# A change to a kernel

A Trainium2 kernel in Tile for eight cores. Each change is traced through the code before it is run; then its result is given, and at the end why.

## The inputs

From the reference program:

~~~python
kernel_name = 'mk_adj_resnorm_d1_adj_r2_5a28fe'
_drawn_inputs = setup_float32
def setup_float32(seed: int=0):
    np.random.seed(seed)
    _w = jnp.asarray
    def _rec_inputs():
        import jax
        import jax.numpy as jnp
        _gk = jax.random.key(0)
        x = 7.22e-05 + 1 * jax.random.normal(jax.random.fold_in(_gk, 1), (128, 128, 512), jnp.float32)
        _a = jax.random.bernoulli(jax.random.fold_in(_gk, 2), 0.125, (128, 128, 128))
        _a = jnp.logical_or(_a, jnp.swapaxes(_a, -1, -2))
        _a = jnp.logical_or(_a, jnp.eye(128, dtype=bool))
        _af = _a.astype(jnp.float32)
        _af = _af * jax.random.uniform(jax.random.fold_in(_gk, 3), (128, 128, 128), jnp.float32, 0.05, 4.42607)
        adj = _af
        return (x, adj)
    x, adj = _rec_inputs()
    def _L0_gnn_setup():
        import jax, jax.numpy as jnp
        import numpy as np
        NUM_HEADS = 16
        key = jax.random.key(0)
        ks = jax.random.split(key, 7)
        B, N, D = (16, 256, 512)
        return {'x': jax.random.normal(ks[0], (B, N, D), dtype=jnp.float32), 'spatial_encoding': jax.random.normal(ks[1], (B, N, N), dtype=jnp.float32), 'edge_encoding': jax.random.normal(ks[2], (B, N, N), dtype=jnp.float32), 'Wq': jax.random.normal(ks[3], (D, D), dtype=jnp.float32) * D ** (-0.5), 'Wk': jax.random.normal(ks[4], (D, D), dtype=jnp.float32) * D ** (-0.5), 'Wv': jax.random.normal(ks[5], (D, D), dtype=jnp.float32) * D ** (-0.5), 'Wo': jax.random.normal(ks[6], (D, D), dtype=jnp.float32) * D ** (-0.5)}
    _L0_gnn_all = _L0_gnn_setup()
    _L0_gnn_in = {k: v for k, v in _L0_gnn_all.items() if k in ('Wq', 'Wk', 'Wv', 'Wo')}
    del _L0_gnn_all
    return {'x': x, 'adj': adj, 'L0_gnn_Wq': _L0_gnn_in['Wq'], 'L0_gnn_Wk': _L0_gnn_in['Wk'], 'L0_gnn_Wv': _L0_gnn_in['Wv'], 'L0_gnn_Wo': _L0_gnn_in['Wo']}
def setup_float32(seed=0):
    import zlib
    import numpy as np
    out = dict(_drawn_inputs(seed))
    spreads = {}
    factors = {}
    for name, (base, spread) in spreads.items():
        noise = np.random.default_rng([zlib.crc32(name.encode()), seed]).standard_normal(out[name].shape)
        drawn = base * np.exp(spread * noise) if base else spread * noise
        out[name] = jnp.asarray(drawn.astype(out[name].dtype))
    for name, factor in factors.items():
        out[name] = (out[name] * factor).astype(out[name].dtype)
    return out
def setup_inputs():
    return {k: jnp.asarray(v).astype(jnp.bfloat16) for k, v in setup_float32(0).items()}
~~~

## The kernel

This version passes the check below.

~~~python
from concourse import mybir, bass
from concourse.masks import make_identity
from concourse.libnrt import PhysicalAddress, get_dma_mask_from_physical, logical_to_physical_core_id
ACT = mybir.ActivationFunctionType
ALU = mybir.AluOpType
BF = mybir.dt.bfloat16
F32 = mybir.dt.float32
POOL, SP = mybir.EngineType.Pool, mybir.EngineType.SP
NB, N, D, H, HD = 16, 128, 512, 16, 32
GB = 4
BIG = 1e30
def input_shard_spec():
    return {
        "x": (("core_a", "core_b", "hbm"), None, None),
        "adj": (("core_a", "core_b", "hbm"), None, None),
    }
def kernel(tc, ins, outs):
    nc = tc.nc
    out = outs[0]
    recv = nc.dram_tensor("recv_y", [8, NB, N, D], BF)
    with (
        tc.sbuf_pool(name="const", bufs=1) as const,
        tc.sbuf_pool(name="work", bufs=2) as work,
        tc.sbuf_pool(name="small", bufs=3) as small,
        tc.psum_pool(name="ps", bufs=1) as ps,
    ):
        w_raw = {}
        for i, k in enumerate(("q", "k", "v", "o")):
            w_raw[k] = const.tile([128, 4, D], BF, name=f"w_{k}")
        x_sb = const.tile([128, NB, D], BF, name="x_sb")
        adj = const.tile([128, NB, N], BF, name="adj")
        def load_w(k, eng):
            eng.dma_start(out=w_raw[k][:], in_=ins[f"L0_gnn_W{k}"].rearrange("(c p) d -> p c d", p=128))
        def load_x(g, eng):
            eng.dma_start(
                out=x_sb[:, g * GB:(g + 1) * GB, :],
                in_=ins["x"][g * GB:(g + 1) * GB].rearrange("b n d -> n b d"),
            )
        load_w("q", nc.sync)
        load_x(0, nc.sync)
        load_w("k", nc.sync)
        load_w("v", nc.sync)
        nc.sync.dma_start(out=adj[:], in_=ins["adj"].rearrange("b n m -> n b m"))
        load_w("o", nc.sync)
        for g in range(1, NB // GB):
            load_x(g, nc.sync)
        idf = const.tile([128, 128], F32, name="idf")
        make_identity(nc, idf[:])
        idb = const.tile([128, 128], BF, name="idb")
        nc.vector.tensor_copy(idb[:], idf[:])
        def psw(shape, dt, name):
            return ps.tile(shape, dt, name=name, tag="w", bufs=4)
        wt = {}
        def transpose_w(k):
            wt[k] = const.tile([128, 4, D], BF, name=f"wt_{k}")
            for half in range(2):
                p = psw([128, 2, D], BF, "wtp")
                for kk in range(2):
                    for c in range(4):
                        dk = 2 * half + kk
                        nc.tensor.transpose(p[:, kk, c * 128:(c + 1) * 128], w_raw[k][:, c, dk * 128:(dk + 1) * 128], idb[:])
                nc.vector.tensor_copy(wt[k][:, 2 * half:2 * half + 2, :], p[:])
        groups = {}
        def start_group(g):
            xT = work.tile([128, 4, GB * N], BF, name="xT")
            for half in range(2):
                p = psw([128, 2, GB * N], BF, "xtp")
                for kk in range(2):
                    for b in range(GB):
                        dk = 2 * half + kk
                        nc.tensor.transpose(p[:, kk, b * N:(b + 1) * N], x_sb[:, g * GB + b, dk * 128:(dk + 1) * 128], idb[:])
                nc.vector.tensor_copy(xT[:, 2 * half:2 * half + 2, :], p[:])
            qT = work.tile([128, 4, GB * N], BF, name="qT")
            kT = work.tile([128, 4, GB * N], BF, name="kT")
            v = work.tile([128, GB, H, HD + 1], BF, name="v")
            nc.gpsimd.memset(v[:, :, :, HD:HD + 1], 1.0)
            groups[g] = (xT, qT, kT, v)
        def project_qk(g, name, c):
            xT, qT, kT, v = groups[g]
            p = psw([128, GB * N], F32, "pp")
            for dk in range(4):
                nc.tensor.matmul(p[:], lhsT=wt[name][:, dk, c * 128:(c + 1) * 128], rhs=xT[:, dk, :], start=dk == 0, stop=dk == 3)
            if name == "q":
                nc.scalar.mul(qT[:, c, :], p[:], 0.5 * D ** -0.5)
            else:
                nc.scalar.copy(kT[:, c, :], p[:])
        def project_v(g, b):
            xT, qT, kT, v = groups[g]
            p = psw([128, D], F32, "pp")
            for dk in range(4):
                nc.tensor.matmul(p[:], lhsT=xT[:, dk, b * N:(b + 1) * N], rhs=wt["v"][:, dk, :], start=dk == 0, stop=dk == 3)
            nc.scalar.copy(v[:, b, :, 0:HD], p[:].rearrange("p (h d) -> p h d", h=H))
        mhalf = const.tile([128, 1], F32, name="mhalf")
        nc.gpsimd.memset(mhalf[:], -0.5)
        ys, state = [], {}
        def head(s):
            return 4 * (s % 4) + s // 4
        def core(b):
            g, i = divmod(b, GB)
            xT, qT, kT, v = groups[g]
            cols = slice(i * N, (i + 1) * N)
            S = [ps.tile([128, 4, N], F32, name=f"S{j}", tag=f"S{j}") for j in range(4)]
            for c in range(4):
                for j in range(4):
                    r = slice(32 * j, 32 * j + 32)
                    nc.tensor.matmul(S[j][:, c, :], lhsT=qT[r, c, cols], rhs=kT[r, c, cols], start=True, stop=True, tile_position=(32 * j, 0))
            nm = small.tile([128, H], F32, name="nm")
            P = work.tile([128, H, N], BF, name="P")
            for half in range(2):
                na = work.tile([128, 8, N], F32, name="na")
                for s in range(8):
                    j, c = divmod(8 * half + s, 4)
                    nc.vector.tensor_tensor_reduce(out=na[:, s, :], in0=S[j][:, c, :], in1=adj[:, b, :], scale=-2.0, scalar=3e38, op0=ALU.add, op1=ALU.min, accum_out=nm[:, 4 * j + c:4 * j + c + 1])
                hs = slice(8 * half, 8 * half + 8)
                nc.gpsimd.tensor_tensor(na[:], na[:], nm[:, hs].unsqueeze(2).to_broadcast([128, 8, N]), op=ALU.subtract)
                nc.scalar.activation(P[:, hs, :], na[:], ACT.Exp, scale=-1.0)
            zb = small.tile([128, H], F32, name="zb")
            nc.gpsimd.tensor_scalar(zb[:], nm[:], 0.0, BIG, op0=ALU.is_equal, op1=ALU.mult)
            state[b] = (P, zb)
        def tail(b):
            g, i = divmod(b, GB)
            xT, qT, kT, v = groups[g]
            P, zb = state.pop(b)
            PT = work.tile([128, H, N], BF, name="PT")
            o_sb = work.tile([128, H, HD], BF, name="o_sb")
            for half in range(2):
                p = psw([128, 8, N], BF, "ptp")
                for s in range(8):
                    nc.tensor.transpose(p[:, s, :], P[:, 8 * half + s, :], idb[:])
                nc.vector.tensor_copy(PT[:, 8 * half:8 * half + 8, :], p[:])
            ov = o_sb[:].rearrange("p (c j) d -> p j c d", j=4)
            for half in range(2):
                po = psw([128, 8, HD + 1], F32, "po")
                for s in range(8):
                    nc.tensor.matmul(po[:, s, :], lhsT=PT[:, 8 * half + s, :], rhs=v[:, i, head(8 * half + s), :], start=True, stop=True)
                t = small.tile([128, 8], F32, name="t")
                den = small.tile([128, 8], F32, name="den")
                sums = po[:, :, HD]
                nc.vector.scalar_tensor_tensor(t[:], sums, -127.998, zb[:, 8 * half:8 * half + 8], op0=ALU.add, op1=ALU.mult)
                nc.vector.tensor_tensor(den[:], t[:], sums, op=ALU.max)
                nc.vector.reciprocal(den[:], den[:])
                nc.vector.tensor_tensor(
                    ov[:, 2 * half:2 * half + 2], po[:, :, 0:HD].rearrange("p (j c) d -> p j c d", j=2),
                    den[:].rearrange("p (j c) -> p j c", j=2).unsqueeze(3).to_broadcast([128, 2, 4, HD]), op=ALU.mult)
            pt = psw([128, 4, N], BF, "otp")
            of = o_sb[:].rearrange("p h d -> p (h d)")
            for c in range(4):
                nc.tensor.transpose(pt[:, c, :], of[:, c * 128:(c + 1) * 128], idb[:])
            oT = work.tile([128, 4, N], BF, name="oT")
            nc.scalar.copy(oT[:], pt[:])
            py = psw([128, D], F32, "py")
            nc.tensor.matmul(py[:], lhsT=idb[:], rhs=x_sb[:, b, :], start=True, stop=False)
            for c in range(4):
                nc.tensor.matmul(py[:], lhsT=oT[:, c, :], rhs=wt["o"][:, c, :], start=False, stop=c == 3)
            st = small.tile([128, 6], F32, name="st")
            nc.vector.bn_stats(st[:], py[:])
            mv = small.tile([128, 2], F32, name="mv")
            nc.vector.bn_aggr(mv[:], st[:])
            rs = small.tile([128, 3], F32, name="rs")
            nc.gpsimd.tensor_scalar(rs[:, 0:1], mv[:, 1:2], 1e-5, 0.0, op0=ALU.add, op1=ALU.max)
            nc.gpsimd.tensor_tensor(rs[:, 1:2], rs[:, 0:1], mhalf[:], op=ALU.pow)
            nc.gpsimd.tensor_scalar(rs[:, 2:3], mv[:, 0:1], -1.0, rs[:, 1:2], op0=ALU.mult, op1=ALU.mult)
            y = const.tile([128, D], BF, name=f"y{b}")
            nc.scalar.activation(y[:], py[:], ACT.Identity, bias=rs[:, 2:3], scale=rs[:, 1:2])
            ys.append(y)
        def send(cc, bs):
            for arm in tc.SwitchCoreId([POOL, SP], n=256):
                rank = arm.logical % 8
                root = logical_to_physical_core_id(arm.logical - rank, arm.node_id_4)
                if rank == 0:
                    if bs[0] == 0:
                        cc.wait_entry_barrier(synchronizes=[recv[:]])
                    total = sum(bin(get_dma_mask_from_physical(logical_to_physical_core_id(arm.logical + r, arm.node_id_4), root)).count("1") for r in range(1, 8))
                    for b in bs:
                        nc.sync.dma_start(out=out[b], in_=ys[b][:])
                        cc.wait_inc(cc.sems[b], total, acquire=[recv[:, b]])
                        nc.sync.dma_start(
                            out=out[:].rearrange("(r b) n d -> b r (n d)", b=NB)[b, 1:8].rearrange("r (q e) -> q r e", q=16),
                            in_=recv[:, b].rearrange("r n d -> r (n d)")[1:8].rearrange("r (q e) -> q r e", q=16),
                        )
                else:
                    pa = PhysicalAddress.from_phys(root, node_id=arm.node_id_4)
                    mask = get_dma_mask_from_physical(int(arm) % 128, root)
                    for b in bs:
                        cc.remote_dma(recv[rank, b], ys[b][:], remote_sem=cc.sems[b], pid=pa.pnc, routing_id=pa.rid, dma_engine_mask=mask)
        transpose_w("q")
        start_group(0)
        for c in range(4):
            project_qk(0, "q", c)
        transpose_w("k")
        for c in range(4):
            project_qk(0, "k", c)
        with tc.collective(replica_groups=[list(range(8))], shared_outs=[recv[:]], sems=NB) as cc:
            for b in range(NB):
                g, i = divmod(b, GB)
                core(b)
                if b == 0:
                    transpose_w("v")
                    for k in range(GB):
                        project_v(0, k)
                    transpose_w("o")
                if b > 0:
                    tail(b - 1)
                if g + 1 < NB // GB:
                    if i == 0:
                        start_group(g + 1)
                    project_qk(g + 1, "q", i)
                    project_qk(g + 1, "k", i)
                    project_v(g + 1, i)
                if b > 1:
                    send(cc, [b - 2])
            tail(NB - 1)
            send(cc, [NB - 2, NB - 1])
~~~

## The check

Each version is built for the chip and then run in the instruction-level simulator with its race detector on. The run must end, and the outputs must be finite and agree with the reference within bounds. A version can fail by a data race, a semaphore race, a deadlock, NaN or inf, wrong values, a read of memory that it has not written, or a refusal by the build. The simulator fills memory that was never written with NaN and refuses most reads of bytes that still belong to an earlier tile. Tile gives a tile its slot at its first write; tiles of one tag take their slots in the order in which the code first writes them, while other ready work may be reordered; a deadlock over slots is found when the kernel is built.

## Change 1, to the kernel above

~~~diff
--- before.py
+++ after.py
@@ -49,37 +49,46 @@
         idb = const.tile([128, 128], BF, name="idb")
         nc.vector.tensor_copy(idb[:], idf[:])
         def psw(shape, dt, name):
-            return ps.tile(shape, dt, name=name, tag="w", bufs=4)
+            return ps.tile(shape, dt, name=name, tag="w", bufs=3)
         wt = {}
-        def transpose_w(k):
-            wt[k] = const.tile([128, 4, D], BF, name=f"wt_{k}")
-            for half in range(2):
+        def transpose_w(k, half):
+            if half == 0:
+                wt[k] = const.tile([128, 4, D], BF, name=f"wt_{k}")
+            if True:
                 p = psw([128, 2, D], BF, "wtp")
                 for kk in range(2):
                     for c in range(4):
                         dk = 2 * half + kk
                         nc.tensor.transpose(p[:, kk, c * 128:(c + 1) * 128], w_raw[k][:, c, dk * 128:(dk + 1) * 128], idb[:])
-                nc.vector.tensor_copy(wt[k][:, 2 * half:2 * half + 2, :], p[:])
+                (nc.vector.tensor_copy if half else nc.scalar.copy)(wt[k][:, 2 * half:2 * half + 2, :], p[:])
         groups = {}
-        def start_group(g):
+        v_tiles = [const.tile([128, GB, H, HD + 1], BF, name=f"v{k}") for k in range(3)]
+        for v in v_tiles:
+            nc.gpsimd.memset(v[:, :, :, HD:HD + 1], 1.0)
+        def alloc_group(g):
             xT = work.tile([128, 4, GB * N], BF, name="xT")
-            for half in range(2):
-                p = psw([128, 2, GB * N], BF, "xtp")
-                for kk in range(2):
-                    for b in range(GB):
-                        dk = 2 * half + kk
-                        nc.tensor.transpose(p[:, kk, b * N:(b + 1) * N], x_sb[:, g * GB + b, dk * 128:(dk + 1) * 128], idb[:])
-                nc.vector.tensor_copy(xT[:, 2 * half:2 * half + 2, :], p[:])
             qT = work.tile([128, 4, GB * N], BF, name="qT")
             kT = work.tile([128, 4, GB * N], BF, name="kT")
-            v = work.tile([128, GB, H, HD + 1], BF, name="v")
-            nc.gpsimd.memset(v[:, :, :, HD:HD + 1], 1.0)
+            v = v_tiles[g % 3]
             groups[g] = (xT, qT, kT, v)
+        def x_transpose(g, half):
+            if half == 0:
+                alloc_group(g)
+            xT = groups[g][0]
+            p = psw([128, 2, GB * N], BF, "xtp")
+            for kk in range(2):
+                for b in range(GB):
+                    dk = 2 * half + kk
+                    nc.tensor.transpose(p[:, kk, b * N:(b + 1) * N], x_sb[:, g * GB + b, dk * 128:(dk + 1) * 128], idb[:])
+            (nc.vector.tensor_copy if half else nc.scalar.copy)(xT[:, 2 * half:2 * half + 2, :], p[:])
         def project_qk(g, name, c):
             xT, qT, kT, v = groups[g]
             p = psw([128, GB * N], F32, "pp")
             for dk in range(4):
                 nc.tensor.matmul(p[:], lhsT=wt[name][:, dk, c * 128:(c + 1) * 128], rhs=xT[:, dk, :], start=dk == 0, stop=dk == 3)
+            return p
+        def evict_qk(g, name, c, p):
+            xT, qT, kT, v = groups[g]
             if name == "q":
                 nc.scalar.mul(qT[:, c, :], p[:], 0.5 * D ** -0.5)
             else:
@@ -89,80 +98,98 @@
             p = psw([128, D], F32, "pp")
             for dk in range(4):
                 nc.tensor.matmul(p[:], lhsT=xT[:, dk, b * N:(b + 1) * N], rhs=wt["v"][:, dk, :], start=dk == 0, stop=dk == 3)
+            return p
+        def evict_v(g, b, p):
+            v = groups[g][3]
             nc.scalar.copy(v[:, b, :, 0:HD], p[:].rearrange("p (h d) -> p h d", h=H))
         mhalf = const.tile([128, 1], F32, name="mhalf")
         nc.gpsimd.memset(mhalf[:], -0.5)
-        ys, state = [], {}
+        ys = {}
         def head(s):
             return 4 * (s % 4) + s // 4
-        def core(b):
-            g, i = divmod(b, GB)
-            xT, qT, kT, v = groups[g]
-            cols = slice(i * N, (i + 1) * N)
-            S = [ps.tile([128, 4, N], F32, name=f"S{j}", tag=f"S{j}") for j in range(4)]
-            for c in range(4):
-                for j in range(4):
-                    r = slice(32 * j, 32 * j + 32)
-                    nc.tensor.matmul(S[j][:, c, :], lhsT=qT[r, c, cols], rhs=kT[r, c, cols], start=True, stop=True, tile_position=(32 * j, 0))
-            nm = small.tile([128, H], F32, name="nm")
-            P = work.tile([128, H, N], BF, name="P")
-            for half in range(2):
-                na = work.tile([128, 8, N], F32, name="na")
+        class Batch:
+            def __init__(self, b):
+                self.b = b
+                self.g, self.i = divmod(b, GB)
+            def scores(self):
+                xT, qT, kT, v = groups[self.g]
+                cols = slice(self.i * N, (self.i + 1) * N)
+                self.S = [ps.tile([128, 4, N], F32, name=f"S{j}", tag=f"S{j}") for j in range(4)]
+                for c in range(4):
+                    for j in range(4):
+                        r = slice(32 * j, 32 * j + 32)
+                        nc.tensor.matmul(self.S[j][:, c, :], lhsT=qT[r, c, cols], rhs=kT[r, c, cols], start=True, stop=True, tile_position=(32 * j, 0))
+                self.nm = small.tile([128, H], F32, name="nm")
+                self.P = work.tile([128, H, N], BF, name="P")
+                self.na = [None, None]
+            def bias_max(self, j):
+                if j % 2 == 0:
+                    self.na[j // 2] = work.tile([128, 8, N], F32, name=f"na{j // 2}")
+                na = self.na[j // 2]
+                for c in range(4):
+                    nc.vector.tensor_tensor_reduce(out=na[:, 4 * (j % 2) + c, :], in0=self.S[j][:, c, :], in1=adj[:, self.b, :], scale=-2.0, scalar=3e38, op0=ALU.add, op1=ALU.min, accum_out=self.nm[:, 4 * j + c:4 * j + c + 1])
+            def shift(self, half, eng=None):
+                na = self.na[half]
+                (eng or nc.gpsimd).tensor_tensor(na[:], na[:], self.nm[:, 8 * half:8 * half + 8].unsqueeze(2).to_broadcast([128, 8, N]), op=ALU.subtract)
+            def expo(self, half):
+                nc.scalar.activation(self.P[:, 8 * half:8 * half + 8, :], self.na[half][:], ACT.Exp, scale=-1.0)
+            def zero_rows(self):
+                self.zb = small.tile([128, H], F32, name="zb")
+                nc.gpsimd.tensor_scalar(self.zb[:], self.nm[:], 0.0, BIG, op0=ALU.is_equal, op1=ALU.mult)
+            def p_transpose(self, half):
+                if half == 0:
+                    self.PT = work.tile([128, H, N], BF, name="PT")
+                    self.o_sb = work.tile([128, H, HD], BF, name="o_sb")
+                    self.po = [None, None]
+                p = self.pt = psw([128, 8, N], BF, "ptp")
                 for s in range(8):
-                    j, c = divmod(8 * half + s, 4)
-                    nc.vector.tensor_tensor_reduce(out=na[:, s, :], in0=S[j][:, c, :], in1=adj[:, b, :], scale=-2.0, scalar=3e38, op0=ALU.add, op1=ALU.min, accum_out=nm[:, 4 * j + c:4 * j + c + 1])
-                hs = slice(8 * half, 8 * half + 8)
-                nc.gpsimd.tensor_tensor(na[:], na[:], nm[:, hs].unsqueeze(2).to_broadcast([128, 8, N]), op=ALU.subtract)
-                nc.scalar.activation(P[:, hs, :], na[:], ACT.Exp, scale=-1.0)
-            zb = small.tile([128, H], F32, name="zb")
-            nc.gpsimd.tensor_scalar(zb[:], nm[:], 0.0, BIG, op0=ALU.is_equal, op1=ALU.mult)
-            state[b] = (P, zb)
-        def tail(b):
-            g, i = divmod(b, GB)
-            xT, qT, kT, v = groups[g]
-            P, zb = state.pop(b)
-            PT = work.tile([128, H, N], BF, name="PT")
-            o_sb = work.tile([128, H, HD], BF, name="o_sb")
-            for half in range(2):
-                p = psw([128, 8, N], BF, "ptp")
+                    nc.tensor.transpose(p[:, s, :], self.P[:, 8 * half + s, :], idb[:])
+            def p_evict(self, half, copy):
+                copy(self.PT[:, 8 * half:8 * half + 8, :], self.pt[:])
+            def pv(self, half):
+                v = groups[self.g][3]
+                po = self.po[half] = psw([128, 8, HD + 1], F32, "po")
                 for s in range(8):
-                    nc.tensor.transpose(p[:, s, :], P[:, 8 * half + s, :], idb[:])
-                nc.vector.tensor_copy(PT[:, 8 * half:8 * half + 8, :], p[:])
-            ov = o_sb[:].rearrange("p (c j) d -> p j c d", j=4)
-            for half in range(2):
-                po = psw([128, 8, HD + 1], F32, "po")
-                for s in range(8):
-                    nc.tensor.matmul(po[:, s, :], lhsT=PT[:, 8 * half + s, :], rhs=v[:, i, head(8 * half + s), :], start=True, stop=True)
+                    nc.tensor.matmul(po[:, s, :], lhsT=self.PT[:, 8 * half + s, :], rhs=v[:, self.i, head(8 * half + s), :], start=True, stop=True)
+            def normalize(self, half):
+                po = self.po[half]
+                ov = self.o_sb[:].rearrange("p (c j) d -> p j c d", j=4)
                 t = small.tile([128, 8], F32, name="t")
                 den = small.tile([128, 8], F32, name="den")
                 sums = po[:, :, HD]
-                nc.vector.scalar_tensor_tensor(t[:], sums, -127.998, zb[:, 8 * half:8 * half + 8], op0=ALU.add, op1=ALU.mult)
+                nc.vector.scalar_tensor_tensor(t[:], sums, -127.998, self.zb[:, 8 * half:8 * half + 8], op0=ALU.add, op1=ALU.mult)
                 nc.vector.tensor_tensor(den[:], t[:], sums, op=ALU.max)
                 nc.vector.reciprocal(den[:], den[:])
                 nc.vector.tensor_tensor(
                     ov[:, 2 * half:2 * half + 2], po[:, :, 0:HD].rearrange("p (j c) d -> p j c d", j=2),
                     den[:].rearrange("p (j c) -> p j c", j=2).unsqueeze(3).to_broadcast([128, 2, 4, HD]), op=ALU.mult)
-            pt = psw([128, 4, N], BF, "otp")
-            of = o_sb[:].rearrange("p h d -> p (h d)")
-            for c in range(4):
-                nc.tensor.transpose(pt[:, c, :], of[:, c * 128:(c + 1) * 128], idb[:])
-            oT = work.tile([128, 4, N], BF, name="oT")
-            nc.scalar.copy(oT[:], pt[:])
-            py = psw([128, D], F32, "py")
-            nc.tensor.matmul(py[:], lhsT=idb[:], rhs=x_sb[:, b, :], start=True, stop=False)
-            for c in range(4):
-                nc.tensor.matmul(py[:], lhsT=oT[:, c, :], rhs=wt["o"][:, c, :], start=False, stop=c == 3)
-            st = small.tile([128, 6], F32, name="st")
-            nc.vector.bn_stats(st[:], py[:])
-            mv = small.tile([128, 2], F32, name="mv")
-            nc.vector.bn_aggr(mv[:], st[:])
-            rs = small.tile([128, 3], F32, name="rs")
-            nc.gpsimd.tensor_scalar(rs[:, 0:1], mv[:, 1:2], 1e-5, 0.0, op0=ALU.add, op1=ALU.max)
-            nc.gpsimd.tensor_tensor(rs[:, 1:2], rs[:, 0:1], mhalf[:], op=ALU.pow)
-            nc.gpsimd.tensor_scalar(rs[:, 2:3], mv[:, 0:1], -1.0, rs[:, 1:2], op0=ALU.mult, op1=ALU.mult)
-            y = const.tile([128, D], BF, name=f"y{b}")
-            nc.scalar.activation(y[:], py[:], ACT.Identity, bias=rs[:, 2:3], scale=rs[:, 1:2])
-            ys.append(y)
+            def o_transpose(self):
+                pt = self.ot = psw([128, 4, N], BF, "otp")
+                of = self.o_sb[:].rearrange("p h d -> p (h d)")
+                for c in range(4):
+                    nc.tensor.transpose(pt[:, c, :], of[:, c * 128:(c + 1) * 128], idb[:])
+            def o_evict(self):
+                self.oT = work.tile([128, 4, N], BF, name="oT")
+                nc.scalar.copy(self.oT[:], self.ot[:])
+            def project_o(self):
+                py = self.py = ps.tile([128, D], F32, name="py", tag="py", bufs=1)
+                nc.tensor.matmul(py[:], lhsT=idb[:], rhs=x_sb[:, self.b, :], start=True, stop=False)
+                for c in range(4):
+                    nc.tensor.matmul(py[:], lhsT=self.oT[:, c, :], rhs=wt["o"][:, c, :], start=False, stop=c == 3)
+            def stats(self):
+                st = small.tile([128, 6], F32, name="st")
+                nc.vector.bn_stats(st[:], self.py[:])
+                self.mv = small.tile([128, 2], F32, name="mv")
+                nc.vector.bn_aggr(self.mv[:], st[:])
+            def rstd(self):
+                rs = self.rs = small.tile([128, 3], F32, name="rs")
+                nc.gpsimd.tensor_scalar(rs[:, 0:1], self.mv[:, 1:2], 1e-5, 0.0, op0=ALU.add, op1=ALU.max)
+                nc.gpsimd.tensor_tensor(rs[:, 1:2], rs[:, 0:1], mhalf[:], op=ALU.pow)
+                nc.gpsimd.tensor_scalar(rs[:, 2:3], self.mv[:, 0:1], -1.0, rs[:, 1:2], op0=ALU.mult, op1=ALU.mult)
+            def apply(self):
+                y = self.y = const.tile([128, D], BF, name=f"y{self.b}")
+                nc.scalar.activation(y[:], self.py[:], ACT.Identity, bias=self.rs[:, 2:3], scale=self.rs[:, 1:2])
+                ys[self.b] = y
         def send(cc, bs):
             for arm in tc.SwitchCoreId([POOL, SP], n=256):
                 rank = arm.logical % 8
@@ -183,31 +210,88 @@
                     mask = get_dma_mask_from_physical(int(arm) % 128, root)
                     for b in bs:
                         cc.remote_dma(recv[rank, b], ys[b][:], remote_sem=cc.sems[b], pid=pa.pnc, routing_id=pa.rid, dma_engine_mask=mask)
-        transpose_w("q")
-        start_group(0)
-        for c in range(4):
-            project_qk(0, "q", c)
-        transpose_w("k")
-        for c in range(4):
-            project_qk(0, "k", c)
+        def period(p, cc):
+            cur = Batch(p) if p < NB else None
+            B[p] = cur
+            p1 = B.get(p - 1)
+            p2 = B.get(p - 2)
+            p3 = B.get(p - 3)
+            g, i = divmod(p, GB)
+            g1 = g + 1 if g + 1 < NB // GB else None
+            if cur:
+                cur.scores()
+            if p3:
+                p3.apply()
+            if p1:
+                p1.p_transpose(0)
+            if cur:
+                cur.bias_max(0)
+            if p1:
+                p1.p_evict(0, nc.vector.tensor_copy)
+            if g1 is not None:
+                pq = project_qk(g1, "q", i)
+                evict_qk(g1, "q", i, pq)
+            if p1:
+                p1.p_transpose(1)
+                p1.p_evict(1, nc.scalar.copy)
+            if cur:
+                cur.bias_max(1)
+                cur.shift(0)
+            if g1 is not None:
+                pk = project_qk(g1, "k", i)
+                evict_qk(g1, "k", i, pk)
+            if p1:
+                p1.pv(0)
+            if cur:
+                cur.bias_max(2)
+                cur.expo(0)
+                cur.bias_max(3)
+                cur.shift(1)
+                cur.zero_rows()
+            if p1:
+                p1.pv(1)
+                p1.normalize(0)
+                p1.normalize(1)
+            if p2:
+                p2.project_o()
+            if p == 0:
+                for half in range(2):
+                    transpose_w("v", half)
+                for k in range(GB):
+                    evict_v(0, k, project_v(0, k))
+                for half in range(2):
+                    transpose_w("o", half)
+            if g1 is not None:
+                pv = project_v(g1, i)
+                evict_v(g1, i, pv)
+            if i == GB - 1 and g + 2 < NB // GB:
+                x_transpose(g + 2, 0)
+                x_transpose(g + 2, 1)
+            if p1:
+                p1.o_transpose()
+            if cur:
+                cur.expo(1)
+            if p1:
+                p1.o_evict()
+            if p2:
+                p2.stats()
+                p2.rstd()
+            if p >= 3:
+                send(cc, [p - 3])
+        B = {}
         with tc.collective(replica_groups=[list(range(8))], shared_outs=[recv[:]], sems=NB) as cc:
-            for b in range(NB):
-                g, i = divmod(b, GB)
-                core(b)
-                if b == 0:
-                    transpose_w("v")
-                    for k in range(GB):
-                        project_v(0, k)
-                    transpose_w("o")
-                if b > 0:
-                    tail(b - 1)
-                if g + 1 < NB // GB:
-                    if i == 0:
-                        start_group(g + 1)
-                    project_qk(g + 1, "q", i)
-                    project_qk(g + 1, "k", i)
-                    project_v(g + 1, i)
-                if b > 1:
-                    send(cc, [b - 2])
-            tail(NB - 1)
-            send(cc, [NB - 2, NB - 1])
+            with tc.manual_schedule(engines={mybir.EngineType.PE, mybir.EngineType.DVE, mybir.EngineType.Activation, POOL}):
+                for half in range(2):
+                    transpose_w("q", half)
+                x_transpose(0, 0)
+                x_transpose(0, 1)
+                for c in range(4):
+                    evict_qk(0, "q", c, project_qk(0, "q", c))
+                for half in range(2):
+                    transpose_w("k", half)
+                for c in range(4):
+                    evict_qk(0, "k", c, project_qk(0, "k", c))
+                x_transpose(1, 0)
+                x_transpose(1, 1)
+                for p in range(NB + 3):
+                    period(p, cc)
~~~

### Trace

1. Hunks in order.
 - `psw`: tag "w" goes from 4 slots to 3.
 - `transpose_w(k, half)`: one half per call; half 0 is evicted by ScalarE, half 1 by VectorE.
 - `v_tiles`: three const tiles with ones columns set once; `alloc_group` picks `v_tiles[g % 3]`.
 - `project_*`, `evict_*`: matmul and eviction are split apart.
 - `ys`: list becomes dict.
 - `Batch`: `core` and `tail` are cut into methods; `na` becomes tags `na0` and `na1`; `py` gets its own tag with one slot.
 - `period`: a three-deep pipeline; the send for batch p-3 sits at the end of period p.
 - The main loop runs 19 periods inside `manual_schedule` for PE, DVE, Activation and POOL.

2. PSUM space. `S0..S3` take one bank each ([128,4,128] F32 = 2048 B), "w" takes 3 (largest tile 2048 B: `[128,2,D]` BF or `[128,512]` F32), and `py` takes 1. 4+3+1 = 8 banks, exactly the 8 that the Trainium skill's PSUM page gives. `po` is 8*33*4 = 1056 B, inside one bank. It fits.

3. SBUF space. The three `v` tiles cost 3*4224 B in place of two rotating ones, and the second `na` tag adds 8 KiB. The const total is about 81 KiB and work about 60 KiB. That is far below the roughly 208 KiB usable.

4. Trip counts. `range(NB + 3)` gives p = 0..18.
 - p=0: only `cur`; `g1`=1.
 - p=3: x_transpose(2), since g+2=2<4; batch 0 gets `apply`, then `send(cc,[0])`.
 - p=7: x_transpose(3). p=11: g+2=4, none.
 - p=16: `cur`=None is stored as B[16]; p1=15, p2=14, p3=13.
 - p=17: `B.get(16)` is None; project_o(15).
 - p=18: apply(15), send 15.
 Every batch gets each stage once, and every `ys[b]` is set before its send. The first send still has `bs[0] == 0`, so the entry barrier remains.

5. Are all names bound before use? `groups[1]` is made by `x_transpose(1, 0)` before period 0's `project_qk(1,...)`. `wt["v"]` is made at p=0 ahead of `project_v(0,k)` and `project_v(1,0)`. `wt["o"]` is made in period 0 and first read at p=2. `self.po`, `PT` and `o_sb` are created in `p_transpose(0)` before use, and `zb` in period b before `normalize` in b+1. Closed.

6. Does any v tile get overwritten early? v(g) is last read by `pv` for batch 4g+3, in period 4g+4. v(g+3) shares its tile, and its first eviction is in period 4(g+2) = 4g+8. Only g=3 reuses tile 0: written in periods 8..11, while v(0) was last read at period 4. The eviction writes `0:HD`, so the ones column survives.

7. Rotating SBUF tiles with two slots. xT(2) is first written at p=3; xT(0)'s last reader is project_v(0,3) in period 0. xT(3) is written at p=7, after xT(1)'s last read `project_v(1,3)` in period 3. qT(2) is first written at p=4; qT(0) was last read by scores(3). P(b+2) is written in period b+2; P(b) was read in period b+1. oT(b) is written in period b+1 and read in b+2, so two are live at most briefly, because project_o precedes the next o_evict. `rs` spans two periods against three slots. All lifetimes fit.

8. Can fixed order plus three "w" slots deadlock? A steady period allocates on TensorE: ptp0, pp(q), ptp1, pp(k), po0, po1, pp(v), [xtp0, xtp1], otp.
 - For pp(k) it is enough that ptp0 is freed by DVE `p_evict(0)`, which follows only bias_max(0), whose scores came first on PE.
 - For po0 it is enough that q is evicted: ACT does it right after apply.
 - For po1 it is enough that ptp1 is evicted by ACT: next in its order.
 - For pp(v) it is enough that k is evicted: ACT, before `expo(0)`.
 - For xtp0 it is enough that po0 is freed: DVE `normalize(0)`, after bias_max(3), all on scores already done.
 - For xtp1 it is enough that po1 is freed: `normalize(1)`.
 - For otp it is enough that pp(v) is freed: ACT, behind expo(0), which needs Pool shift(0), which needs bias_max(1).
 Nothing here waits on later work.

9. Across the period edge it is enough for next ptp0 that xtp0 is freed (ACT copy), for next q that xtp1 is (DVE copy, before stats), for next ptp1 that otp is, freed by `o_evict` after `expo(1)`, whose shift(1) is already in Pool's order. Without x transposes the releases that are enough are po1, pp(v) and otp, equally earlier. For p≥12, in the order ptp0, ptp1, po0, po1, otp, it is enough for po1 that ptp0 is freed and for otp that ptp1 is, both evicted early. The suspicion closes there.

10. Period 0: pp(q), pp(k), wtp, wtp, pp x4, wtp, wtp, pp(v). For the second wtp it is enough that q is evicted, done by ACT early. The first pp needs a slot, for which k's is enough, and both halves of wt["v"]; DVE copies half 1 after bias_max(3), which depends only on scores. Later ones follow ACT evictions in the same order. The prologue alternates ACT and DVE copies in the same order as PE, so it drains.

11. `py` with one slot: project_o(p-2) needs apply(p-3), at ACT's head in the period. That needs `rs` from Pool's rstd(p-3), issued in period p-1 before that period's send. DVE stats(p-2) comes after normalize and needs only project_o. No cycle.

12. Does the send block Pool fatally on rank 0? A `wait_inc` for batch b waits on the other cores' remote DMA of batch b, whose `ys[b]` they make without rank 0's outputs. Rank 0's own `rstd` precedes the send in Pool order. The per-batch semaphores and `total` are unchanged. It only delays shift.

13. Values and legality. nm columns 0..7 are written by bias_max(0) and (1) before shift(0); columns 8..15 by (2),(3) before shift(1) and zero_rows. `4*(j%2)+c` matches the old s modulo 8. The head mapping and the normalize slices match. ScalarE reading BF from PSUM into SBUF is allowed by the skill's PSUM table. Pool's compute in `Batch` touches only SBUF tiles (`na`, `nm`, `zb`, `mv`, `rs`, `mhalf`). Row tiles still write separate S banks, and py's accumulation has a bank to itself, so no other `start` clears it.

14. Weighing. Nothing found fails. How `manual_schedule` treats `SwitchCoreId` blocks on Pool is not printed. The riskiest new access is otp and the next ptp tiles in three "w" slots under fixed order, closed by `p1.o_evict()` following `cur.expo(1)`, whose inputs are all issued earlier. The forecast is a pass.

Verdict before the run: it passes the check (chance of passing: 84 in 100).

### Result

The version passed the check.

## Why change 1 passed

A near version deadlocked:

~~~text
concourse.bass_interp.DeadlockException: Deadlock detected!
Tile v_791 (needed by I-792, InstMemset from kernel.py::70) is waiting for a slot of tag 'v' (without tag= or offset=, a tile's tag is its name) of pool 'work' (bufs=2); all of that tag's slots are held by v_159, v_253.
Tile po_1250 (needed by I-1251, InstMatmult from kernel.py::151) is waiting for a slot of tag 'w' of pool 'ps' (bufs=3); all of that tag's slots are held by pp_1223, pp_1244, ptp_1229.
If the tiles on a line above must be live at the same time, raise bufs= for their tag or give some of them another tag.
[cut]
~~~

From that version to this one:

~~~diff
--- before.py
+++ after.py
@@ -63,10 +63,12 @@
                 (nc.vector.tensor_copy if half else nc.scalar.copy)(wt[k][:, 2 * half:2 * half + 2, :], p[:])
         groups = {}
+        v_tiles = [const.tile([128, GB, H, HD + 1], BF, name=f"v{k}") for k in range(3)]
+        for v in v_tiles:
+            nc.gpsimd.memset(v[:, :, :, HD:HD + 1], 1.0)
         def alloc_group(g):
             xT = work.tile([128, 4, GB * N], BF, name="xT")
             qT = work.tile([128, 4, GB * N], BF, name="qT")
             kT = work.tile([128, 4, GB * N], BF, name="kT")
-            v = work.tile([128, GB, H, HD + 1], BF, name="v")
-            nc.gpsimd.memset(v[:, :, :, HD:HD + 1], 1.0)
+            v = v_tiles[g % 3]
             groups[g] = (xT, qT, kT, v)
         def x_transpose(g, half):
~~~

The change could most easily have broken at the group change in period 3, where `x_transpose(2, 0)` calls `alloc_group(2)`. The line that keeps it right is `v = v_tiles[g % 3]`, with the ones columns set once before the schedule starts.

In the near version `alloc_group` ran a Pool memset into a third `v` of a two-slot pool. That memset needs the slot of v(0), whose last reader is batch 3's `pv`, issued in period 4. The two holders `v_159` and `v_253` are likely v(0) and v(1).

In the fixed Pool order, `p2.rstd()` for batch 1 follows the memset. `p3.apply()` for batch 1 heads ScalarE's period 4 and needs that `rs`. Behind it stand the evictions of pp(q), ptp1 and pp(k), which fits the holders `pp_1223`, `ptp_1229` and `pp_1244`. All three "w" slots stay held, so `po_1250` cannot start, `pv` cannot run and v(0) is not released: a cycle.

With three const tiles no memset stands in that order. The shared tile is rewritten first in period 8, after its last read in period 4. The slot rule comes from the message; the order comes from the code.

On a chip. No chip run of this version is shown, and a pass in the simulator leaves that open.

The trace in hindsight. The forecast was right. Step 6 came nearest: its periods 4 and 8 recount correctly, but it tested only overwriting. The fixed Pool order that made a waiting memset fatal was not followed, and step 14 names `otp` as the riskiest access instead.

Step 12 is false in "It only delays shift": `wait_inc` executes nothing by default and holds no engine; later accesses of the acquired `recv` slice wait.

Step 10 is false in "The prologue alternates ACT and DVE copies": the eight transpose evictions alternate, but all eight projection evictions are on ScalarE. Its "Later ones follow ACT evictions" is too broad as well: the slot of the `transpose_w("v", 1)` tile, which one of the next `pp` tiles takes, is freed by the VectorE copy.

Step 14 left the treatment of `SwitchCoreId` under `manual_schedule` open; the pass shows only that it causes no failure in this build. The slot chain of step 11 recounts correctly; those of steps 8 and 9 give for each tile a release that is enough, though any free slot of tag "w" serves.

To carry over. When a change fixes the engine order by hand, check each instruction that first writes a rotating tile: the last reader of the slot it needs must not depend on anything issued behind it on the same engine, including through evictions that free PSUM slots.
